# Output projection of the first sequence: plain products for the early head groups and Winograd products for the later ones, summed in shared PSUM banks, with the weight-sum schedule rearranged

A Trainium2 kernel in Tile, reviewed for correctness before it was run.

## The reference

~~~python
import numpy as np
import jax
import jax.numpy as jnp
def _softmax(x, axis=-1):
    return jax.nn.softmax(x, axis=axis)
def _gelu(x):
    return jax.nn.gelu(x, approximate=True)
def _silu(x):
    return jax.nn.silu(x)
def _sigmoid(x):
    return jax.nn.sigmoid(x)
def _layernorm(x, axis=-1, eps=1e-05):
    m = jnp.mean(x, axis=axis, keepdims=True)
    v = jnp.var(x, axis=axis, keepdims=True)
    return (x - m) / jnp.sqrt(v + eps)
def _scatter_add(tgt, idx, src, axis=0):
    return tgt.at[idx].add(src)
def _segment_sum(src, seg, n):
    return jax.ops.segment_sum(src, seg, n)
kernel_name = 'mk_seq_preln_d1_jaxref_r8_a25073'
def setup_inputs(seed: int=0):
    np.random.seed(seed)
    _w = jnp.asarray
    def _L0_attn_setup():
        import jax, jax.numpy as jnp
        import numpy as np
        N_HEADS = 16
        N_KV_HEADS = 4
        HEAD_DIM = 128
        D_MODEL = 256
        SINK = 4
        WINDOW = 32
        B, T = (2, 256)
        def _sink_window_mask(t: int) -> jnp.ndarray:
            pos = jnp.arange(t)
            q = pos[:, None]
            k = pos[None, :]
            return (k <= q) & ((k < SINK) | (k >= q - WINDOW + 1))
        def _masked_softmax(scores: jnp.ndarray, mask: jnp.ndarray) -> jnp.ndarray:
            floor = jnp.finfo(scores.dtype).min
            ms = jnp.where(mask, scores, floor)
            row_max = jnp.max(ms, axis=-1, keepdims=True)
            row_max = jnp.where(jnp.isfinite(row_max), row_max, jnp.zeros_like(row_max))
            ex = jnp.exp(ms - row_max) * mask.astype(scores.dtype)
            denom = jnp.maximum(jnp.sum(ex, axis=-1, keepdims=True), 1e-09)
            return ex / denom
        key = jax.random.key(seed)
        k0, k1, k2, k3, k4 = jax.random.split(key, 5)
        s = 1.0 / np.sqrt(D_MODEL)
        return {'x': jax.random.normal(k0, (B, T, D_MODEL), dtype=jnp.float32), 'wq': jax.random.normal(k1, (N_HEADS * HEAD_DIM, D_MODEL), dtype=jnp.float32) * s, 'wk': jax.random.normal(k2, (N_KV_HEADS * HEAD_DIM, D_MODEL), dtype=jnp.float32) * s, 'wv': jax.random.normal(k3, (N_KV_HEADS * HEAD_DIM, D_MODEL), dtype=jnp.float32) * s, 'wo': jax.random.normal(k4, (D_MODEL, N_HEADS * HEAD_DIM), dtype=jnp.float32) * s}
    _L0_attn_in = _L0_attn_setup()
    def _L0_ffn_setup():
        import jax, jax.numpy as jnp
        import numpy as np
        QMAX = 127.0
        QMIN = -128.0
        key = jax.random.key(seed)
        k1, k2, k3 = jax.random.split(key, 3)
        B, N, D, O = (4, 512, 256, 256)
        x = jax.random.normal(k1, (B, N, D), dtype=jnp.float32)
        weight = jax.random.normal(k2, (O, D), dtype=jnp.float32)
        bias = jax.random.normal(k3, (O,), dtype=jnp.float32)
        return {'x': x, 'weight': weight, 'bias': bias}
    _L0_ffn_in = _L0_ffn_setup()
    _d = {'L0_attn_x': _L0_attn_in['x'], 'L0_attn_wq': _L0_attn_in['wq'], 'L0_attn_wk': _L0_attn_in['wk'], 'L0_attn_wv': _L0_attn_in['wv'], 'L0_attn_wo': _L0_attn_in['wo'], 'L0_ffn_weight': _L0_ffn_in['weight'], 'L0_ffn_bias': _L0_ffn_in['bias']}
    _x0 = _d['L0_attn_x']
    _d['L0_attn_x'] = jax.random.normal(jax.random.fold_in(jax.random.key(seed), 1), (16, 256, 256), dtype=_x0.dtype)
    del _x0
    return _d
def reference(L0_attn_x, L0_attn_wq, L0_attn_wk, L0_attn_wv, L0_attn_wo, L0_ffn_weight, L0_ffn_bias):
    def _L0_attn_ref(x, wq, wk, wv, wo):
        import jax, jax.numpy as jnp
        import numpy as np
        N_HEADS = 16
        N_KV_HEADS = 4
        HEAD_DIM = 128
        D_MODEL = 256
        SINK = 4
        WINDOW = 32
        B, T = (2, 256)
        def _sink_window_mask(t: int) -> jnp.ndarray:
            pos = jnp.arange(t)
            q = pos[:, None]
            k = pos[None, :]
            return (k <= q) & ((k < SINK) | (k >= q - WINDOW + 1))
        def _masked_softmax(scores: jnp.ndarray, mask: jnp.ndarray) -> jnp.ndarray:
            floor = jnp.finfo(scores.dtype).min
            ms = jnp.where(mask, scores, floor)
            row_max = jnp.max(ms, axis=-1, keepdims=True)
            row_max = jnp.where(jnp.isfinite(row_max), row_max, jnp.zeros_like(row_max))
            ex = jnp.exp(ms - row_max) * mask.astype(scores.dtype)
            denom = jnp.maximum(jnp.sum(ex, axis=-1, keepdims=True), 1e-09)
            return ex / denom
        b, t, _ = x.shape
        group = N_HEADS // N_KV_HEADS
        q = (x @ wq.T).reshape(b, t, N_HEADS, HEAD_DIM).transpose(0, 2, 1, 3)
        k = (x @ wk.T).reshape(b, t, N_KV_HEADS, HEAD_DIM).transpose(0, 2, 1, 3)
        v = (x @ wv.T).reshape(b, t, N_KV_HEADS, HEAD_DIM).transpose(0, 2, 1, 3)
        k_full = jnp.repeat(k, group, axis=1)
        v_full = jnp.repeat(v, group, axis=1)
        scores = jnp.einsum('bhtd,bhsd->bhts', q, k_full) / np.sqrt(HEAD_DIM)
        mask = _sink_window_mask(t)[None, None, :, :]
        attn = _masked_softmax(scores.astype(jnp.float32), mask).astype(x.dtype)
        out = jnp.einsum('bhts,bhsd->bhtd', attn, v_full)
        out = out.transpose(0, 2, 1, 3).reshape(b, t, N_HEADS * HEAD_DIM)
        return out @ wo.T
    def _L0_ffn_ref(x, weight, bias):
        import jax, jax.numpy as jnp
        import numpy as np
        QMAX = 127.0
        QMIN = -128.0
        w_max = jnp.clip(jnp.max(jnp.abs(weight), axis=1, keepdims=True), 1e-08, None)
        w_scale = w_max / QMAX
        w_q = jnp.clip(jnp.round(weight / w_scale), QMIN, QMAX).astype(jnp.int8)
        w_scale = w_scale.squeeze(1).astype(jnp.float32)
        x_max = jnp.max(jnp.abs(x), axis=2, keepdims=True)
        x_scale = jnp.maximum(x_max / QMAX, 1e-12)
        x_q = jnp.clip(jnp.round(x / x_scale), QMIN, QMAX).astype(jnp.int8)
        acc = jnp.einsum('bnd,od->bno', x_q.astype(jnp.int32), w_q.astype(jnp.int32))
        y = acc.astype(jnp.float32) * x_scale.astype(jnp.float32) * w_scale[None, None, :]
        y = y + bias
        return y.astype(x.dtype)
    x = L0_attn_x
    x = x + _L0_attn_ref(_layernorm(x, axis=-1), L0_attn_wq, L0_attn_wk, L0_attn_wv, L0_attn_wo)
    x = x + _L0_ffn_ref(_layernorm(x, axis=-1), L0_ffn_weight, L0_ffn_bias)
    return x
_drawn_inputs = setup_inputs
def setup_inputs(seed=0):
    import zlib
    import numpy as np
    out = dict(_drawn_inputs(seed))
    spreads = {}
    factors = {}
    for name, (base, spread) in spreads.items():
        noise = np.random.default_rng([zlib.crc32(name.encode()), seed]).standard_normal(out[name].shape)
        drawn = base * np.exp(spread * noise) if base else spread * noise
        out[name] = jnp.asarray(drawn.astype(out[name].dtype))
    for name, factor in factors.items():
        out[name] = (out[name] * factor).astype(out[name].dtype)
    return out
~~~

## The kernel before

This version passed the check below.

~~~python
import math
from contextlib import ExitStack
import concourse.bass as bass
import concourse.tile as tile
from concourse import mybir
from concourse._compat import with_exitstack
from concourse.masks import make_identity
FP = mybir.dt.float32
BF = mybir.dt.bfloat16
AF = mybir.ActivationFunctionType
ALU = mybir.AluOpType
AX = mybir.AxisListType
NEG = -3.0e38
MAGIC = 12582912.0
LN_EPS = 1e-5
def in_written_order(tc):
    last = {}
    for ins in tc.nc.cur_bb.bb.instructions:
        if ins.engine in last:
            tc.add_manual_dep(
                ins, last[ins.engine].name,
                mybir.DependencyInfo(mybir.DependencyClass.NoSync, mybir.DependencyReason.DATA),
                reason="written order",
            )
        last[ins.engine] = ins
@with_exitstack
def kernel_body(
    ctx: ExitStack,
    tc: tile.TileContext,
    x: bass.AP,
    wqT: bass.AP,
    wkT: bass.AP,
    wvT: bass.AP,
    woT: bass.AP,
    wf: bass.AP,
    bias: bass.AP,
    out: bass.AP,
):
    nc = tc.nc
    pe, dve, act, pool, sp = nc.tensor, nc.vector, nc.scalar, nc.gpsimd, nc.sync
    B, T, DM = x.shape
    P = 128
    D = 128
    H = wqT.shape[1] // D
    G = wkT.shape[1] // D
    HG = H // G
    NC = DM // P
    NT = T // P
    SINK, WIN = 4, 32
    assert T == 2 * P and DM == 2 * P and HG == 4
    QB = 32
    NBLK = P // QB
    SB = T // QB
    NK = SINK + 2 * QB
    NCH = 3
    NKP = NCH * QB
    assert WIN == QB and HG * QB == P
    SCALE = 1.0 / math.sqrt(D)
    const = ctx.enter_context(tc.tile_pool(name="const", bufs=1))
    xp = ctx.enter_context(tc.tile_pool(name="xp", bufs=6))
    p1 = ctx.enter_context(tc.tile_pool(name="p1", bufs=1))
    p2 = ctx.enter_context(tc.tile_pool(name="p2", bufs=2))
    p3 = ctx.enter_context(tc.tile_pool(name="p3", bufs=3))
    dram = ctx.enter_context(tc.tile_pool(name="dram", bufs=3, space=bass.MemoryType.DRAM))
    ps_s = ctx.enter_context(tc.tile_pool(name="ps_s", bufs=1, space=bass.MemoryType.PSUM))
    ps_t = ctx.enter_context(tc.tile_pool(name="ps_t", bufs=1, space=bass.MemoryType.PSUM))
    ps_y = ctx.enter_context(tc.tile_pool(name="ps_y", bufs=1, space=bass.MemoryType.PSUM))
    ps_q = ctx.enter_context(tc.tile_pool(name="ps_q", bufs=1, space=bass.MemoryType.PSUM))
    ps_m = ctx.enter_context(tc.tile_pool(name="ps_m", bufs=2, space=bass.MemoryType.PSUM))
    x_v = x.rearrange("n (t p) d -> n p t d", p=P)
    out_v = out.rearrange("n (t p) d -> n p t d", p=P)
    xts = {}
    def load_x(n):
        if n < B:
            xts[n] = xp.tile([P, NT, DM], FP, tag="x", name=f"x_{n}")
            sp.dma_start(xts[n], x_v[n])
    xts[0] = xp.tile([P, NT, DM], FP, tag="x", name="x_0")
    for t in range(NT):
        sp.dma_start(xts[0][:, t], x_v[0, :, t])
    wv_sb = const.tile([P, NC, G * D], FP, name="wv_sb")
    sp.dma_start(wv_sb, wvT.rearrange("(c p) n -> p c n", p=P))
    wk_sb = const.tile([P, NC, G * D], FP, name="wk_sb")
    sp.dma_start(wk_sb, wkT.rearrange("(c p) n -> p c n", p=P))
    wq_sb = const.tile([P, NC, H * D], FP, name="wq_sb")
    wqT_v = wqT.rearrange("(c p) n -> p c n", p=P)
    for g in range(G):
        sl = slice(g * HG * D, (g + 1) * HG * D)
        sp.dma_start(wq_sb[:, :, sl], wqT_v[:, :, sl])
    load_x(1)
    wo_sb = const.tile([P, H, DM], FP, name="wo_sb")
    wf_sb = p1.tile([P, NC, DM], FP, tag="yo", name="wf_sb")
    bias_bc = const.tile([P, DM], FP, name="bias_bc")
    def other_loads():
        woT_v = woT.rearrange("(h p) n -> p h n", p=P)
        for g in range(G):
            sp.dma_start(wo_sb[:, g * HG : (g + 1) * HG, :], woT_v[:, g * HG : (g + 1) * HG, :])
        sp.dma_start(wf_sb, wf.rearrange("(c p) d -> p c d", p=P))
        sp.dma_start(bias_bc, bias.partition_broadcast(P))
    ident = const.tile([P, P], FP, name="ident")
    make_identity(nc, ident)
    ident16 = const.tile([P, P], BF, name="ident16")
    ones = const.tile([P, P], FP, name="ones")
    masks = const.tile([P, NT, NBLK, NK], FP, name="masks")
    half = const.tile([P, NT], FP, name="half")
    pool.memset(half, -0.5)
    root = const.tile([P, 1], FP, name="root")
    pool.memset(root, 0.5)
    floor = const.tile([P, NBLK], FP, name="floor")
    pool.memset(floor, 1e-9)
    magic = const.tile([P, 1], FP, name="magic")
    pool.memset(magic, MAGIC)
    def keep(ap, base, cm, step):
        pool.affine_select(
            out=ap, in_=ap, compare_op=ALU.is_ge, fill=NEG, base=base,
            pattern=[[step, ap.shape[1]]], channel_multiplier=cm,
        )
    scores = [const.tile([P, NBLK, NKP], FP, name=f"scores_{j}") for j in range(2)]
    for j in range(2):
        pool.memset(scores[j], 0.0)
    def mask_steps():
        def build(b):
            pool.memset(masks[:, 0, b, :], 0.0)
            if b < 2:
                pool.memset(masks[:, 0, b, 2 * QB :], NEG)
            if b == 0:
                pool.memset(masks[:, 0, b, 0:QB], NEG)
            for h in range(HG):
                m = masks[h * QB : (h + 1) * QB, 0, b, 0 : 2 * QB]
                keep(m, QB, 1, -1)
                if b == 1:
                    keep(m[:, SINK:], SINK - 1, -1, 1)
                elif b == 2:
                    keep(m, -1, -1, 1)
        def others():
            like = masks[:, 0, 2:3, :]
            pool.tensor_copy(masks[:, 0, 3:, :], like)
            pool.tensor_copy(masks[:, 1], like.to_broadcast([P, NBLK, NK]))
            pool.tensor_copy(ident16, ident)
            pool.memset(ones, 1.0)
        return [lambda b=b: build(b) for b in (2, 0, 1)] + [others]
    def statistics(src, tiles, tag, eng=pool):
        st = p2.tile([P, NT, nc.vector.BN_STATS_DIM], FP, tag="st", name=f"st_{tag}")
        mv = p3.tile([P, NT, nc.vector.BN_AGGR_DIM], FP, tag="mv", name=f"mv_{tag}")
        for j in tiles:
            dve.bn_stats(st[:, j, :], src[:, j, :])
        for j in tiles:
            dve.bn_aggr(mv[:, j, :], st[:, j, :])
        js = slice(tiles[0], tiles[-1] + 1)
        eng.tensor_scalar(mv[:, js, 1], mv[:, js, 1], LN_EPS, None, ALU.add)
        pool.tensor_tensor(mv[:, js, 1], mv[:, js, 1], half[:, js], ALU.pow)
        return mv
    def standardise(dst, src, mv, tiles):
        for j in tiles:
            dve.tensor_scalar(dst[:, j, :], src[:, j, :], mv[:, j, 0:1], mv[:, j, 1:2], ALU.subtract, ALU.mult)
    wqfT = const.tile([P, NC, DM], BF, name="wqfT")
    wsc_bc = const.tile([P, DM], FP, name="wsc_bc")
    def ffn_weight_steps():
        ws = p1.tile([P, NC], FP, name="ws")
        wq16 = p1.tile([P, NC, DM], BF, tag="h16", name="wq16")
        diag = p1.tile([P, 6, D], FP, tag="pc", name="diag")[:, 0:NC]
        wr = p1.tile([P, NC], FP, name="wr")
        def scales():
            dve.tensor_reduce(ws, wf_sb, AX.X, ALU.max, apply_absolute_value=True)
            dve.tensor_scalar(ws, ws, 1e-8, 1.0 / 127.0, ALU.max, ALU.mult)
            dve.reciprocal(wr, ws)
        def quantise():
            for c in range(NC):
                dve.tensor_scalar(wf_sb[:, c, :], wf_sb[:, c, :], wr[:, c : c + 1], MAGIC, ALU.mult, ALU.add)
            pool.tensor_scalar(wf_sb, wf_sb, MAGIC + 127.0, MAGIC - 128.0, ALU.min, ALU.max)
        def diagonals():
            for c in range(NC):
                dve.tensor_scalar_mul(diag[:, c, :], ident, ws[:, c : c + 1])
        def narrow():
            dve.tensor_scalar_add(wq16, wf_sb, -MAGIC)
        def turn():
            for c in range(NC):
                pt = ps_m.tile([P, NC, P], BF, tag="m", name=f"wt_{c}")
                for o in range(NC):
                    pe.transpose(pt[:, o, :], wq16[:, o, c * P : (c + 1) * P], ident16)
                act.copy(wqfT[:, c, :], pt.rearrange("p o n -> p (o n)"))
        def spread_scales():
            pw = ps_m.tile([P, DM], FP, tag="m", name="pw")
            for c in range(NC):
                pe.matmul(pw[:, c * P : (c + 1) * P], ones, diag[:, c, :], start=True, stop=True)
            act.copy(wsc_bc, pw)
        return [scales, quantise, diagonals, narrow, turn, spread_scales]
    REGION = {2: (0, 0), 6: (0, 1), 1: (0, 2), 7: (0, 3), 4: (1, 0), 5: (1, 1), 3: (1, 2)}
    def y_banks(name):
        return [ps_y.tile([P, NBLK, P], FP, tag=f"y{k}", name=f"{name}_{k}") for k in range(2)]
    def region(p, i):
        return p[REGION[i][0]][:, REGION[i][1]]
    def fast_queries(n, h=0):
        return n > 0 and (n, h) != (B - 1, H - 2)
    def fast_output(n):
        return 0 < n < B - 1
    def left_sums(s, a11, a12, a21, a22):
        pool.tensor_add(s[0], a21, a22)
        pool.tensor_sub(s[1], s[0], a11)
        pool.tensor_sub(s[2], a11, a21)
        pool.tensor_sub(s[3], a12, s[1])
    def right_sums(t, b11, b12, b21, b22):
        pool.tensor_sub(t[0], b12, b11)
        pool.tensor_sub(t[1], b22, t[0])
        pool.tensor_sub(t[2], b22, b12)
        pool.tensor_sub(t[3], b21, t[1])
    LARGE_FIRST = (1, 2, 6, 7, 4, 5, 3)
    def products(p, factors, order=LARGE_FIRST):
        a, sa, b, sb = factors
        pairs = {
            1: (a[0][0], b[0][0]), 2: (a[0][1], b[1][0]), 6: (sa[1], sb[1]), 7: (sa[2], sb[2]),
            4: (a[1][1], sb[3]), 5: (sa[0], sb[0]), 3: (sa[3], b[1][1]),
        }
        for i in order:
            yield region(p, i), *pairs[i]
    SMALL_FIRST = (4, 5, 3, 1, 2, 6, 7)
    turn_of = [0]
    def q_bank(other, name):
        return ps_q.tile([P, NBLK, P], FP, tag=f"q{turn_of[0] ^ other}", name=name)
    def banks_of_chunk(name):
        p = [ps_m.tile([P, NBLK, P], FP, tag="m", name=f"{name}_0"), q_bank(0, f"{name}_1")]
        turn_of[0] ^= 1
        return p
    def combine(eng, p, p1, c11_u, v, c12, c21_c22):
        u = c11_u[:, 1]
        def like(x, to):
            return x if to.ndim == x.ndim else x.rearrange("p ... (k i) -> p ... k i", i=to.shape[-1])
        def two(x, to):
            return like(x.unsqueeze(1).to_broadcast([P, 2, D]), to)
        eng.tensor_add(c11_u, like(p[0][:, 0:2], c11_u), two(p1, c11_u))
        eng.tensor_add(v, like(region(p, 7), v), u)
        eng.tensor_add(c21_c22, like(p[1][:, 0:2], c21_c22), v.unsqueeze(1).to_broadcast(c21_c22.shape))
        eng.tensor_add(c12, like(region(p, 5), c12), u)
        eng.tensor_add(c12, like(region(p, 3), c12), c12)
    class Products:
        def __init__(self, p, tag, to):
            self.p, self.tag, self.to, self.p1 = p, tag, to, None
        def first(self):
            self.p1 = p3.tile([P, D], FP, tag="p1", name=f"p1_{self.tag}")
            act.copy(self.p1, region(self.p, 1))
        def both_banks(self):
            copies = [p2.tile([P, 4 - j, P], FP, tag=f"b{j}", name=f"b{j}_{self.tag}") for j in range(2)]
            for k in (1, 0):
                act.copy(copies[k], self.p[k][:, 0 : 4 - k])
            self.p = copies
            self.p1 = region(self.p, 1)
        def combine(self, eng):
            combine(eng, self.p, self.p1, *self.to)
    xns, xnT, qt, kt, vw, xn_sums, mvs = {}, {}, {}, {}, {}, {}, {}
    wq_sums = const.tile([P, G, 4, 2, D], FP, name="wq_sums")
    keys_late = {}
    wk_sums = const.tile([P, 4, 2, D], FP, name="wk_sums")
    wv_sums = const.tile([P, 4, 2, D], FP, name="wv_sums")
    def weight_sums(w, sums):
        w = w.rearrange("p c (j e d) -> p c j e d", j=2, e=2)
        left_sums([sums[:, i] for i in range(4)], *(w[:, c, :, e] for e in range(2) for c in range(NC)))
    def factors(n, w, sums, pair):
        a = [[w[:, c, (2 * pair + e) * D : (2 * pair + e + 1) * D] for c in range(NC)] for e in range(2)]
        return (
            a, [sums[:, i, pair % 2] for i in range(4)],
            xn_blocks(n), [xn_sums[n][:, i] for i in range(4)],
        )
    def xn_blocks(n):
        return [[xnT[n][:, c, j * P : (j + 1) * P] for j in range(NT)] for c in range(NC)]
    def norm_steps(n):
        def stats():
            mvs[n] = statistics(xts[n], range(NT), f"a{n}")
        def norm(t):
            if t == 0:
                xns[n] = p1.tile([P, NT, DM], FP, tag="xn", name=f"xn_{n}")
            standardise(xns[n], xts[n], mvs[n], [t])
        return [stats, lambda: norm(0), lambda: norm(1)]
    def channels(n):
        xn_sums[n] = p2.tile([P, 4, P], FP, tag="xs4", name=f"xs4_{n}")
        b = xn_blocks(n)
        right_sums([xn_sums[n][:, i] for i in range(4)], *b[0], *b[1])
    def turned(n):
        xnT[n] = p2.tile([P, NC, T], FP, tag="xnT", name=f"xnT_{n}")
        pt = ps_m.tile([P, NC, T], FP, tag="m", name=f"xt_{n}")
        for c in range(NC):
            for j in range(NT):
                pe.transpose(pt[:, c, j * P : (j + 1) * P], xns[n][:, j, c * P : (c + 1) * P], ident)
        dve.tensor_copy(xnT[n], pt)
        channels(n)
    def turned_by_blocks(src, pool_of, tag):
        z = p1.tile([P, NQ, NT * NC, QB], FP, tag="zx", name=f"z_{tag}")
        dve.transpose(z, src.rearrange("p t (c q i) -> p q (t c) i", c=NC, q=NQ))
        zd = dram.tile([P, NQ, NT * NC, QB], FP, tag="zx", name=f"zd_{tag}")
        def out():
            for a in range(NQ):
                sp.dma_start(
                    zd[:, a].rearrange("(q j) k i -> j q (k i)", q=NQ),
                    z[a * QB : (a + 1) * QB].rearrange("j q k i -> j q (k i)"),
                )
        def back():
            to = pool_of.tile([P, NC, T], FP, tag=tag.split("_")[0], name=tag)
            for t in range(NT):
                for c in range(NC):
                    sp.dma_start(
                        to[:, c, t * P : (t + 1) * P].rearrange("p (a i) -> p a i", a=NQ), zd[:, :, t * NC + c]
                    )
            return to
        return out, back
    NQ = P // QB
    def first_sequence():
        n = 0
        mv = [statistics(xts[n], [j], f"a{n}_{j}", dve) for j in range(NT)]
        xns[n] = p1.tile([P, NT, DM], FP, tag="xn", name=f"xn_{n}")
        xnT[n] = p2.tile([P, NC, T], FP, tag="xnT", name=f"xnT_{n}")
        for j in range(NT):
            standardise(xns[n], xts[n], mv[j], [j])
        for j in range(NT):
            pt = ps_m.tile([P, NC, P], FP, tag="m", name=f"xt_{n}_{j}")
            for c in range(NC):
                pe.transpose(pt[:, c], xns[n][:, j, c * P : (c + 1) * P], ident)
                (act.copy, dve.tensor_copy)[c](xnT[n][:, c, j * P : (j + 1) * P], pt[:, c])
    def keys_to(n, g, kb):
        k = p2.tile([P, 2, SB, NK], FP, tag="kt", name=f"kt_{n}_{g}")
        for e in range(2):
            kt[n, g + e] = k[:, e]
        act.copy(k[:, :, :, QB : 2 * QB], kb)
        act.copy(k[:, :, 1:, 0:QB], kb[:, :, 0 : SB - 1, :])
        act.copy(k[:, :, 0, 0:QB], kb[:, :, 0, :])
        act.copy(k[:, :, :, 2 * QB :], kb[:, :, 0, 0:SINK].unsqueeze(2).to_broadcast([P, 2, SB, SINK]))
    vws = [const.tile([NKP, SB, 2 * D], FP, name=f"vw_{j}") for j in range(2)]
    def values_buffer(n, pair):
        vw[n, pair] = vws[pair]
    def values_to(n, pair, v, tiles=range(NT)):
        w, fresh = vw[n, pair], n == 0
        b0, b1 = tiles[0] * NBLK, (tiles[-1] + 1) * NBLK
        sp.dma_start(w[1:NKP:NCH, b0:b1], v[b0:b1].rearrange("b k d -> k b d"))
        c1 = min(b1 + 1, SB)
        sp.dma_start(w[0:NKP:NCH, b0 + 1 : c1], v[b0 : c1 - 1].rearrange("b k d -> k b d"))
        if b0 == 0:
            rows = QB if fresh else SINK
            sp.dma_start(w[2 : NCH * (rows - 1) + 3 : NCH], v[0, 0:rows].unsqueeze(1).to_broadcast([rows, SB, 2 * D]))
            if fresh:
                sp.dma_start(w[0:NKP:NCH, 0], v[0])
    def plain_keys(n, g):
        pk = ps_m.tile([P, 2, T], FP, tag="m", name=f"pk_{n}_{g}")
        for e in range(2):
            for c in range(NC):
                pe.matmul(
                    pk[:, e, :], wk_sb[:, c, (g + e) * D : (g + e + 1) * D], xnT[n][:, c, :],
                    start=(c == 0), stop=(c == NC - 1),
                )
        return lambda: keys_to(n, g, pk.rearrange("p e (k i) -> p e k i", i=QB))
    def plain_values(n, t):
        pv = ps_m.tile([P, G * D], FP, tag="m", name=f"pv_{n}_{t}")
        for c in range(NC):
            pe.matmul(
                pv, xnT[n][:, c, t * P : (t + 1) * P], wv_sb[:, c, :],
                start=(c == 0), stop=(c == NC - 1),
            )
        def rest():
            v = p2.tile([P, 3, 2, D], FP, tag="vt", name=f"vt_{n}_{t}")
            act.copy(v[:, 0:2].rearrange("p j e d -> p (j e d)"), pv)
            if t == 0:
                plain_v.append(dram.tile([T, 2, 2 * D], FP, tag="vp", name=f"vp_{n}"))
                for pair in range(2):
                    values_buffer(n, pair)
            vd = plain_v[0]
            sp.dma_start(vd[t * P : (t + 1) * P].rearrange("p j d -> p (j d)"), v[:, 0:2].rearrange("p j e d -> p (j e d)"))
            for pair in range(2):
                values_to(n, pair, vd[:, pair].rearrange("(b k) d -> b k d", k=QB), [t])
        return rest
    plain_v = []
    def keys(n, pair):
        p = banks_of_chunk(f"pk_{n}_{pair}")
        order = LARGE_FIRST if n > 1 and pair == 0 else SMALL_FIRST
        for to, left, right in products(p, factors(n, wk_sb, wk_sums, pair), order):
            pe.matmul(to, left, right, start=True, stop=True)
        k = p1.tile([P, 2, 3, D], FP, tag="ktmp", name=f"ktmp_{n}_{pair}")
        kb = k[:, :, 0:2].rearrange("p e j (k i) -> p e (j k) i", i=QB)
        rest = lambda: keys_to(n, 2 * pair, kb)
        keys_late[rest] = 1 + pair
        return Products(p, f"k_{n}_{pair}", (k[:, 0, 0:3:2], k[:, 1, 2], k[:, 0, 1], k[:, 1, 0:2])), rest
    def values(n, pair):
        p = banks_of_chunk(f"pv_{n}_{pair}")
        order = LARGE_FIRST if (n, pair) == (1, 0) else SMALL_FIRST
        for to, left, right in products(p, factors(n, wv_sb, wv_sums, pair), order):
            pe.matmul(to, right, left, start=True, stop=True)
        v = p2.tile([P, 3, 2, D], FP, tag="vt", name=f"vt_{n}_{pair}")
        def rest():
            vd = dram.tile([T, 2 * D], FP, tag="vd", name=f"vd_{n}_{pair}")
            sp.dma_start(vd.rearrange("(j p) d -> p j d", p=P), v[:, 0:2].rearrange("p j e d -> p j (e d)"))
            values_buffer(n, pair)
            return lambda: values_to(n, pair, vd.rearrange("(b k) d -> b k d", k=QB))
        return Products(p, f"v_{n}_{pair}", (v[:, 0:3:2, 0], v[:, 2, 1], v[:, 1, 0], v[:, 0:2, 1])), rest
    def queries(n, h):
        g, hh = divmod(h, HG)
        if hh == 0:
            qt[n, g] = p2.tile([P, NT + 1, NBLK, HG, QB], FP, tag="qt", name=f"qt_{n}_{g}")
        q = qt[n, g]
        if fast_queries(n, h):
            p = [q_bank(k, f"pq_{n}_{h}_{k}") for k in range(2)]
            for to, left, right in products(p, factors(n, wq_sb, wq_sums[:, g], h // 2)):
                pe.matmul(to, left, right, start=True, stop=True)
            return Products(
                p, f"q_{n}_{h}", (q[:, 0:3:2, :, hh], q[:, 2, :, hh + 1], q[:, 1, :, hh], q[:, 0:2, :, hh + 1])
            )
        if hh == 0:
            pq = q_bank(0, f"pq_{n}_{h}")
            pq = pq.rearrange("p (e j) i -> p e (j i)", e=2)
        else:
            pq = ps_m.tile([P, 2, T], FP, tag="m", name=f"pq_{n}_{h}")
        for e in range(2):
            for c in range(NC):
                pe.matmul(
                    pq[:, e], wq_sb[:, c, (h + e) * D : (h + e + 1) * D], xnT[n][:, c, :],
                    start=(c == 0), stop=(c == NC - 1),
                )
        to = q[:, 0:NT, :, hh : hh + 2, :].rearrange("p t k h i -> p h (t k) i")
        return lambda: act.copy(to, pq.rearrange("p h (k i) -> p h k i", i=QB))
    ss, ads, oTs, pys, o_sums = {}, {}, {}, {}, {}
    wo_sums = const.tile([P, 4, H // 2, D], FP, name="wo_sums")
    def scores_and_turned(u, w):
        if u:
            n, g, t = u
            pss = ps_s.tile([P, NBLK, NK], FP, tag="s", name=f"pss_{n}_{g}_{t}")
        if w:
            sw = ss.pop(w)
            ptd = ps_t.tile([NKP, NBLK * P], FP, tag="t", name=f"ptd_{w[0]}_{w[1]}_{w[2]}")
        for k in range(NBLK):
            if u:
                pe.matmul(
                    pss[:, k, :], qt[n, g][:, t, k].rearrange("p h i -> p (h i)"),
                    kt[n, g][:, t * NBLK + k, :], start=True, stop=True,
                )
            if w:
                pe.transpose(ptd[:, k * P : (k + 1) * P], sw[:, k].rearrange("p i c -> p (i c)"), ident)
        if w:
            ad = ads[w] = p3.tile([NKP, HG, NBLK, QB], FP, tag="ad", name=f"ad_{w[0]}_{w[1]}_{w[2]}")
            act.copy(ad, ptd.rearrange("p (k h i) -> p h k i", k=NBLK, h=HG))
        if u:
            s = ss[u] = scores[units.index(u) % 2]
            dve.scalar_tensor_tensor(s[:, :, 0:NK], pss, SCALE, masks[:, t], ALU.mult, ALU.add)
            nmax = p3.tile([P, NBLK], FP, tag="nmax", name=f"nmax_{n}_{g}_{t}")
            dve.tensor_reduce(nmax, s[:, :, 0:NK], AX.X, ALU.max, negate=True)
        return nmax if u else None
    def weights_turned(n, g, t):
        s = ss.pop((n, g, t))
        z = p2.tile([P, NCH, NBLK, QB], FP, tag="z", name=f"z_{n}_{g}_{t}")
        dve.transpose(z, s.rearrange("p k (c i) -> p c k i", c=NCH))
        zd = dram.tile([P, NCH * P], FP, tag="zd", name=f"zd_{n}_{g}_{t}")
        sp.dma_start(zd, z.rearrange("p c k i -> p (c k i)"))
        def back():
            ad = ads[n, g, t] = p3.tile([NKP, HG, NBLK, QB], FP, tag="ad", name=f"ad_{n}_{g}_{t}")
            sp.dma_start(
                ad.rearrange("p h k i -> p h (k i)"), zd.rearrange("(h j) (c x) -> (j c) h x", h=HG, c=NCH)
            )
        return back
    def exponentials(n, g, t, nmax):
        s = ss[n, g, t]
        sm = p3.tile([P, NBLK], FP, tag="sm", name=f"sm_{n}_{g}_{t}")
        for k in range(NBLK):
            act.activation(
                s[:, k, 0:NK], s[:, k, 0:NK], AF.Exp, bias=nmax[:, k : k + 1], scale=1.0,
                accum_out=sm[:, k : k + 1],
            )
        return sm
    def normalised(n, g, t, sm):
        dve.tensor_tensor(sm, sm, floor, ALU.max)
        dve.reciprocal(sm, sm)
        s = ss[n, g, t]
        if lag(units.index((n, g, t))) == 1:
            z = ss[n, g, t] = p2.tile([P, NBLK, QB, NCH], FP, tag="z", name=f"z_{n}_{g}_{t}")
            dve.tensor_mul(
                z.rearrange("p k i c -> p k c i"), s.rearrange("p k (c i) -> p k c i", c=NCH),
                sm.unsqueeze(2).unsqueeze(3).to_broadcast([P, NBLK, NCH, QB]),
            )
            return
        s = s[:, :, 0:NK]
        dve.tensor_mul(s, s, sm.unsqueeze(2).to_broadcast([P, NBLK, NK]))
    def times_values(n, g, t):
        ad = ads.pop((n, g, t))
        po = ps_m.tile([P, NBLK, HG, QB], FP, tag="m", name=f"po_{n}_{g}_{t}")
        for k in range(NBLK):
            pe.matmul(
                po[:, k], vw[n, g // 2][:, t * NBLK + k, g % 2 * D : (g % 2 + 1) * D], ad[:, :, k],
                start=True, stop=True,
            )
        def rest():
            if t == 0:
                oTs[n, g] = p2.tile([P, NT, HG, P], FP, tag="oT", name=f"oT_{n}_{g}")
            o = oTs[n, g]
            step = HG // 2 if (n, g, t) == units[-1] else HG
            for h in range(0, HG, step):
                hs = slice(h, h + step)
                act.copy(o[:, t, hs].rearrange("p h (k i) -> p k h i", i=QB), po[:, :, hs])
            if t == 1 and fast_output(n):
                s = o_sums[n, g] = p2.tile([P, 4, 2, P], FP, tag="os", name=f"os_{n}_{g}")
                left_sums([s[:, i] for i in range(4)], *(o[:, j, p : p + 2] for j in range(NT) for p in (0, 2)))
        return rest
    def wo_half(g, p, half):
        h = g * HG + 2 * p
        return wo_sb[:, h : h + 2, half * D : (half + 1) * D]
    def output_weight_sums(g):
        t = [wo_sums[:, i, 2 * g : 2 * g + 2] for i in range(4)]
        right_sums(t, *(wo_half(g, p, half) for p in range(2) for half in range(2)))
    def projected(n, g, t, heads=range(HG)):
        if (g, t, heads[0]) == (0, 0, 0):
            pys[n] = y_banks(f"py_{n}")
        py, o = pys[n][t][:, 0:2].rearrange("p i d -> p (i d)"), oTs[n, g]
        last = n == B - 1
        if last and g == heads[0] == 0:
            pe.matmul(py, ident, xts[n][:, t, :], start=True, stop=False)
        for hh in heads:
            h = g * HG + hh
            pe.matmul(py, o[:, t, hh, :], wo_sb[:, h, :], start=(h == 0 and not last), stop=(h == H - 1))
        if g == G - 1 and not last:
            return lambda: dve.tensor_add(xts[n][:, t, :], xts[n][:, t, :], py)
    def projected_fast(n, g, part):
        if (g, part) == (0, 0):
            pys[n] = y_banks(f"py_{n}")
        py, o, s = pys[n], oTs[n, g], o_sums[n, g]
        t = [wo_sums[:, i, 2 * g : 2 * g + 2] for i in range(4)]
        for i, left, right in (
            ((1, o[:, 0, 0:2], wo_half(g, 0, 0)), (2, o[:, 0, 2:4], wo_half(g, 1, 0)), (4, o[:, 1, 2:4], t[3])),
            ((6, s[:, 1], t[1]), (7, s[:, 2], t[2]), (5, s[:, 0], t[0]), (3, s[:, 3], wo_half(g, 1, 1))),
        )[part]:
            for e in range(2):
                pe.matmul(
                    region(py, i), left[:, e], right[:, e],
                    start=(g == 0 and e == 0 and i in (1, 4)), stop=(g == G - 1 and e == 1 and i in (7, 3)),
                )
        if (g, part) == (G - 1, 1):
            f = p1.tile([P, 6, D], FP, tag="pc", name=f"pc_{n}")
            sums = Products(py, f"y_{n}", (f[:, 0:5:4], f[:, 5], f[:, 1], f[:, 2:4]))
            def rest():
                sums.first()
                sums.combine(dve)
                xt = xts[n].rearrange("p t (i d) -> p (t i) d", d=D)
                pool.tensor_add(xt, xt, f[:, 0:4])
            return rest
    def ffn_steps(n):
        xt = xts[n]
        tiles, tag = range(NT), f"{n}"
        h = p1.tile([P, NT, DM], FP, tag="h", name=f"h_{tag}")
        h16 = p1.tile([P, NT, DM], BF, tag="h16", name=f"h16_{tag}") if n == B - 2 else h
        xs = p2.tile([P, NT], FP, tag="xs", name=f"xs_{tag}")
        hT = p1.tile([P, NC, T], BF, tag="hT", name=f"hT_{tag}")
        y = p1.tile([P, NT, DM], FP, tag="yo", name=f"y_{tag}")
        got = []
        def stats():
            got.append(statistics(xt, tiles, f"f{tag}"))
        def norm():
            standardise(h, xt, got[0], tiles)
            if n < B - 2:
                add_bias(pool)
        def scale():
            dve.tensor_reduce(xs, h, AX.X, ALU.max, apply_absolute_value=True)
            dve.tensor_scalar(xs, xs, 1.0 / 127.0, 1e-12, ALU.mult, ALU.max)
        def quantise():
            xr = p2.tile([P, NT], FP, tag="xr", name=f"xr_{tag}")
            dve.reciprocal(xr, xs)
            for j in tiles:
                dve.scalar_tensor_tensor(
                    h[:, j, :], h[:, j, :], xr[:, j : j + 1], magic.to_broadcast([P, DM]), ALU.mult, ALU.add
                )
            pool.tensor_scalar(h, h, MAGIC + 127.0, MAGIC - 128.0, ALU.min, ALU.max)
            pool.tensor_scalar(h16, h, MAGIC, None, ALU.subtract)
        way = []
        def turn():
            if n < B - 2:
                way.extend(turned_by_blocks(h, p1, f"hb_{tag}"))
                return
            pt = ps_m.tile([P, NC, T], BF, tag="m", name=f"ht_{tag}")
            for c in range(NC):
                for j in tiles:
                    pe.transpose(pt[:, c, j * P : (j + 1) * P], h16[:, j, c * P : (c + 1) * P], ident16)
            way.append(pt)
        def out():
            way[0]()
        def back():
            way.append(way[1]())
        def narrow():
            act.copy(hT, way[-1])
        def add_bias(eng):
            eng.tensor_add(xt, xt, bias_bc.unsqueeze(1).to_broadcast([P, NT, DM]))
        def linear():
            pa = ps_m.tile([P, NT, DM], FP, tag="m", name=f"pa_{tag}")
            for j in tiles:
                for c in range(NC):
                    pe.matmul(
                        pa[:, j, :], hT[:, c, j * P : (j + 1) * P], wqfT[:, c, :],
                        start=(c == 0), stop=(c == NC - 1),
                    )
            def rest():
                for j in tiles:
                    dve.scalar_tensor_tensor(y[:, j, :], pa[:, j, :], xs[:, j : j + 1], wsc_bc, ALU.mult, ALU.mult)
                pool.tensor_add(y, y, xt)
                return lambda: sp.dma_start(out_v[n], y)
            return rest
        if n < B - 2:
            return [stats, norm, scale, quantise, turn, out, back, narrow, linear]
        return [stats, norm, scale, quantise, turn, narrow, linear, lambda: add_bias(dve)]
    def last_steps(j):
        n, tag = B - 1, f"last_{j}"
        py = pys[n][j][:, 0:2].rearrange("p i d -> p (i d)")
        d = p1.tile([P, 2, 3, D], FP, tag="ktmp", name=f"d_{tag}")[:, 0, 0:2].rearrange("p i d -> p (i d)")
        x2 = p1.tile([P, 6, D], FP, tag="pc", name=f"x2_{tag}")[:, 0:2].rearrange("p i d -> p (i d)")
        y = p1.tile([P, NT, DM], FP, tag="xn", name=f"y_{tag}")[:, 0]
        mv = p2.tile([P, nc.vector.BN_AGGR_DIM], FP, tag="mv2", name=f"mv_{tag}")
        top, by, xs, least = (p2.tile([P, 1], FP, tag=k, name=f"{k}_{tag}") for k in ("top", "by", "xs1", "least"))
        hT = p2.tile([P, NC, P], BF, tag="hT1", name=f"hT_{tag}")
        def stats():
            st = p2.tile([P, nc.vector.BN_STATS_DIM], FP, tag="st2", name=f"st_{tag}")
            dve.bn_stats(st, py)
            dve.bn_aggr(mv, st)
            pool.tensor_scalar(least, mv[:, 1:2], LN_EPS, 1e-24, ALU.add, ALU.mult)
            pool.tensor_tensor(least, least, root, ALU.pow)
            pool.tensor_scalar(mv[:, 1:2], mv[:, 1:2], LN_EPS, None, ALU.add)
            pool.tensor_tensor(mv[:, 1:2], mv[:, 1:2], half[:, 0:1], ALU.pow)
            dve.tensor_scalar(d, py, mv[:, 0:1], None, ALU.subtract)
            dve.tensor_reduce(top, d, AX.X, ALU.max, apply_absolute_value=True)
            act.copy(x2, py)
        def quantise():
            dve.tensor_scalar(top, top, 1.0 / 127.0, least, ALU.mult, ALU.max)
            dve.reciprocal(by, top)
            pool.tensor_mul(xs, top, mv[:, 1:2])
            if j == 0:
                pool.tensor_add(x2, x2, bias_bc)
            for c in range(NC):
                k = d[:, c * P : (c + 1) * P]
                dve.tensor_scalar(k, k, by, MAGIC, ALU.mult, ALU.add)
                dve.tensor_scalar(k, k, MAGIC + 127.0, MAGIC - 128.0, ALU.min, ALU.max)
        def turn():
            for c in range(NC):
                pt = (ps_s, ps_t)[c].tile([P, P], FP, tag="st"[c], name=f"ht_{tag}_{c}")
                pe.transpose(pt, d[:, c * P : (c + 1) * P], ident)
                dve.tensor_scalar(hT[:, c], pt, MAGIC, None, ALU.subtract)
            if j:
                dve.tensor_add(x2, x2, bias_bc)
        def linear():
            pa = ps_m.tile([P, DM], FP, tag="m", name=f"pa_{tag}")
            for c in range(NC):
                pe.matmul(pa, hT[:, c], wqfT[:, c, :], start=(c == 0), stop=(c == NC - 1))
            dve.scalar_tensor_tensor(y, pa, xs, wsc_bc, ALU.mult, ALU.mult)
            (dve if j else pool).tensor_add(y, y, x2)
            sp.dma_start(out_v[n, :, j], y)
        return [stats, quantise, turn, linear]
    units = [(n, g, t) for n in range(B) for g in range(G) for t in range(NT)]
    units[-3], units[-2] = units[-2], units[-3]
    PER = G * NT
    LAST = ((4, 4), (5, 5), (6, 6), (6, 6), (7, 7), (7, 7), (8, 8), (9, 9))
    FIRST, TAIL = 3, len(units) - 4
    def lag(i):
        return 2 if FIRST <= i < TAIL else 1
    begin, close, chunks, early, asked, shares, small, later = {}, {}, {}, {}, {}, {}, {}, {}
    def at(slot, f, what=small):
        what.setdefault(slot, []).append(f)
    for n in range(B):
        q = (-3, -2, -1, 0, 1, 2, 3, 4)
        if n == 0:
            q = (-1, -1, 0, 0, 1, 1, 2, 4)
            for slot, f in (
                (-1, lambda: plain_values(0, 0)), (-1, lambda: plain_keys(0, 0)),
                (0, lambda: plain_values(0, 1)), (2, lambda: plain_keys(0, 2)),
            ):
                at(slot, f, early)
        else:
            for slot, f, pair in zip((-4, -2, 0, 2), (keys, values, keys, values), (0, 0, 1, 1)):
                at(n * PER + slot, lambda f=f, n=n, pair=pair: f(n, pair), chunks)
        for slot, h in zip(q, range(0, H, 2)):
            at(n * PER + slot, (n, h), asked)
    for n in range(1, B):
        first = n * PER - 14
        places = (0, 1, 1, 2) if n == 1 else (4, 6, 6, 7) if n == 2 else (first - 2, first + 2, first + 4, first + 5)
        for k, slot in enumerate(places[:3]):
            at(slot, lambda n=n, k=k: norm_steps(n)[k]())
        if n == 1:
            at(places[3], lambda n=n: turned(n))
        else:
            def turn(n=n, slot=places[3]):
                out, back = turned_by_blocks(xns[n], p2, f"xnT_{n}")
                at(slot + 1, out, begin)
                at(slot + 2, lambda: xnT.__setitem__(n, back()), begin)
                at(slot + 2, lambda: channels(n))
            at(places[3], turn)
            at(max(first - 4, 0), lambda n=n: load_x(n))
    for i, (n, g, t) in enumerate(units):
        if n == 0:
            at(i + 2 + lag(i), lambda u=(n, g, t): projected(*u), shares)
        elif n == B - 1:
            for slot, heads in zip(LAST[i % PER], ((0, 1), (2, 3))):
                at(slot + i - i % PER, lambda u=(n, g, t, heads): projected(*u), shares)
        elif t == 1:
            for part in range(2):
                at(i + 3 + part, lambda u=(n, g, part): projected_fast(*u), shares)
    at(0, lambda: weight_sums(wv_sb, wv_sums))
    at(1, lambda: weight_sums(wk_sb, wk_sums))
    for g in range(G):
        at((2, 4, 6, 8)[g], lambda g=g: weight_sums(wq_sb[:, :, g * HG * D : (g + 1) * HG * D], wq_sums[:, g]))
        at((9, 10, 11, 14)[g], lambda g=g: output_weight_sums(g))
    at(0, other_loads)
    for slot, f in zip((6, 8, 10, 10, 11, 12), ffn_weight_steps()):
        at(slot, f)
    steps = {}
    for n in range(B - 1):
        done = (n + 1) * PER
        slots = (4, 5, 6, 8, 10, 11, 12, 13, 14) if n < B - 2 else (4, 5, 6, 6, 7, 7, 7, 7)
        if n == B - 3:
            slots = (4, 5, 6, 8, 9, 10, 11, 11, 12)
        for k, slot in enumerate(slots):
            def step(n=n, k=k, slot=done + slot):
                if k == 0:
                    steps[n] = ffn_steps(n)
                rest = steps[n][k]()
                if rest and n == B - 2:
                    at(slot, rest, close)
                elif rest:
                    at(slot + 1, rest(), begin)
            if n < B - 2:
                at(done + slot, step, begin if k in (5, 6) else small)
            else:
                at(done + slot, step, begin if k == 4 else close if k == 6 else small)
    warm = ps_m.tile([P, P], FP, tag="m", name="warm")
    for _ in range(17):
        pe.transpose(warm, ident, ident)
    junk = const.tile([P, NT], FP, name="junk")
    act.copy(junk, half)
    first_sequence()
    for f in mask_steps():
        f()
    for f in early.pop(-1):
        f()()
    for u in asked.pop(-1):
        queries(*u)()
    for f in early[0]:
        f()()
    def get(i):
        return units[i] if 0 <= i < len(units) else None
    waiting, ways = None, {}
    def values_now(i):
        return [times_values(*units[j]) for j in (i - 2, i - 1) if get(j) and j + lag(j) == i]
    def small_steps(i):
        for f in small.pop(i, []):
            f()
    for i in range(len(units) + 2):
        u, w = get(i), get(i - 1) if lag(i - 1) == 1 else None
        chunk = chunks.pop(i, [None])[0]
        nmax = scores_and_turned(u, w)
        if i - 1 in ways:
            ways.pop(i - 1)()
        for f in begin.pop(i, []):
            f()
        if waiting:
            waiting.first()
        shared = shares.pop(i, [])
        combined = []
        for k, f in enumerate(shared):
            combined.append(f())
            if i == len(units) - 1 and k == 1:
                values_out = values_now(i)
            if i > len(units) and k == 0:
                tail[3]()
        if u:
            sm = exponentials(*u, nmax)
        if waiting:
            waiting.combine(dve)
        waiting = None
        if i > len(units) - PER + 4:
            small_steps(i)
        rests = [f() for f in early.pop(i, []) if i]
        if not shared or i >= (B - 1) * PER:
            rests += [queries(n, h) for n, h in asked.get(i, []) if not fast_queries(n, h)]
            asked[i] = [u for u in asked.get(i, []) if fast_queries(*u)]
        if i != len(units) - 1:
            values_out = values_now(i)
        if chunk:
            chunk, chunk_rest = chunk()
            chunk.both_banks()
        for f in rests:
            f()
        if u:
            normalised(*u, sm)
            if lag(i) == 2:
                ways[i] = weights_turned(*u)
        for f in values_out:
            f()
        for f in later.pop(i, []):
            f()
        for n, h in asked.pop(i, []):
            f = queries(n, h)
            if fast_queries(n, h):
                waiting = f
            else:
                f()
        if chunk:
            chunk.combine(pool)
            if chunk_rest in keys_late:
                at(i + keys_late[chunk_rest], chunk_rest, later)
            else:
                at(i + 1, lambda i=i, f=chunk_rest: at(i + 1, f(), later), begin)
        for f in combined:
            if f:
                f()
        if i == len(units) - 1:
            for f in close.pop(i):
                f()
            tail = last_steps(0)
            for f in tail[:2]:
                f()
            for f in close.pop(i):
                f()()
        small_steps(i)
        if i == len(units):
            tail[2]()
    for f in last_steps(1):
        f()
    in_written_order(tc)
def kernel(
    L0_attn_x, L0_attn_wq, L0_attn_wk, L0_attn_wv, L0_attn_wo, L0_ffn_weight, L0_ffn_bias
):
    import numpy as np
    import concourse.bacc as bacc
    from concourse.bass_utils import run_bass_kernel_spmd
    ins = {
        "x": L0_attn_x,
        "wqT": np.asarray(L0_attn_wq).T,
        "wkT": np.asarray(L0_attn_wk).T,
        "wvT": np.asarray(L0_attn_wv).T,
        "woT": np.asarray(L0_attn_wo).T,
        "wf": L0_ffn_weight,
        "bias": L0_ffn_bias,
    }
    nc = bacc.Bacc("TRN2", target_bir_lowering=False, num_devices=1)
    arrays, args = {}, []
    for name, a in ins.items():
        a = np.ascontiguousarray(a)
        arrays[f"in_{name}_dram"] = a
        args.append(
            nc.dram_tensor(f"in_{name}_dram", a.shape, mybir.dt.from_np(a.dtype), kind="ExternalInput").ap()
        )
    args.append(nc.dram_tensor("out_dram", L0_attn_x.shape, FP, kind="ExternalOutput").ap())
    with tile.TileContext(nc) as tc:
        kernel_body(tc, *args)
    r = run_bass_kernel_spmd(nc, [arrays], core_ids=[0])
    return r.results[0]["out_dram"]
~~~

## The change

The first sequence used to project all four head groups with plain matmuls, because the sums of the output weights were not ready in time. Now only groups 0 and 1 are plain, and groups 2 and 3 use the seven-product scheme of the later sequences. The plain results go into product regions that feed exactly one output block (2, 3 and 4), plus a new region 8 for the fourth block, so one combination finishes both kinds. The weight sums for groups 2 and 3 are built earlier, and those for groups 0 and 1 later, to match the new order of use.

~~~diff
--- before.py
+++ after.py
@@ -183,17 +183,18 @@
             for c in range(NC):
                 pe.matmul(pw[:, c * P : (c + 1) * P], ones, diag[:, c, :], start=True, stop=True)
             act.copy(wsc_bc, pw)
         return [scales, quantise, diagonals, narrow, turn, spread_scales]
-    REGION = {2: (0, 0), 6: (0, 1), 1: (0, 2), 7: (0, 3), 4: (1, 0), 5: (1, 1), 3: (1, 2)}
+    REGION = {2: (0, 0), 6: (0, 1), 1: (0, 2), 7: (0, 3), 4: (1, 0), 5: (1, 1), 3: (1, 2), 8: (1, 3)}
     def y_banks(name):
         return [ps_y.tile([P, NBLK, P], FP, tag=f"y{k}", name=f"{name}_{k}") for k in range(2)]
     def region(p, i):
         return p[REGION[i][0]][:, REGION[i][1]]
     def fast_queries(n, h=0):
         return n > 0 and (n, h) != (B - 1, H - 2)
-    def fast_output(n):
-        return 0 < n < B - 1
+    def fast_output(n, g):
+        return n < B - 1 and (n > 0 or g >= FAST_FROM)
+    FAST_FROM = 2
     def left_sums(s, a11, a12, a21, a22):
         pool.tensor_add(s[0], a21, a22)
         pool.tensor_sub(s[1], s[0], a11)
         pool.tensor_sub(s[2], a11, a21)
@@ -486,9 +487,9 @@
             step = HG // 2 if (n, g, t) == units[-1] else HG
             for h in range(0, HG, step):
                 hs = slice(h, h + step)
                 act.copy(o[:, t, hs].rearrange("p h (k i) -> p k h i", i=QB), po[:, :, hs])
-            if t == 1 and fast_output(n):
+            if t == 1 and fast_output(n, g):
                 s = o_sums[n, g] = p2.tile([P, 4, 2, P], FP, tag="os", name=f"os_{n}_{g}")
                 left_sums([s[:, i] for i in range(4)], *(o[:, j, p : p + 2] for j in range(NT) for p in (0, 2)))
         return rest
     def wo_half(g, p, half):
@@ -499,19 +500,26 @@
         right_sums(t, *(wo_half(g, p, half) for p in range(2) for half in range(2)))
     def projected(n, g, t, heads=range(HG)):
         if (g, t, heads[0]) == (0, 0, 0):
             pys[n] = y_banks(f"py_{n}")
-        py, o = pys[n][t][:, 0:2].rearrange("p i d -> p (i d)"), oTs[n, g]
-        last = n == B - 1
-        if last and g == heads[0] == 0:
+        o = oTs[n, g]
+        if n == 0:
+            for hh in heads:
+                h = g * HG + hh
+                for half, i in enumerate(((2, 3), (4, 8))[t]):
+                    pe.matmul(
+                        region(pys[n], i), o[:, t, hh, :], wo_sb[:, h, half * D : (half + 1) * D],
+                        start=(t == h == 0), stop=False,
+                    )
+            return
+        py = pys[n][t][:, 0:2].rearrange("p i d -> p (i d)")
+        if g == heads[0] == 0:
             pe.matmul(py, ident, xts[n][:, t, :], start=True, stop=False)
         for hh in heads:
             h = g * HG + hh
-            pe.matmul(py, o[:, t, hh, :], wo_sb[:, h, :], start=(h == 0 and not last), stop=(h == H - 1))
-        if g == G - 1 and not last:
-            return lambda: dve.tensor_add(xts[n][:, t, :], xts[n][:, t, :], py)
+            pe.matmul(py, o[:, t, hh, :], wo_sb[:, h, :], start=False, stop=(h == H - 1))
     def projected_fast(n, g, part):
-        if (g, part) == (0, 0):
+        if n > 0 and (g, part) == (0, 0):
             pys[n] = y_banks(f"py_{n}")
         py, o, s = pys[n], oTs[n, g], o_sums[n, g]
         t = [wo_sums[:, i, 2 * g : 2 * g + 2] for i in range(4)]
         for i, left, right in (
@@ -520,16 +528,18 @@
         )[part]:
             for e in range(2):
                 pe.matmul(
                     region(py, i), left[:, e], right[:, e],
-                    start=(g == 0 and e == 0 and i in (1, 4)), stop=(g == G - 1 and e == 1 and i in (7, 3)),
+                    start=(n > 0 and g == 0 and e == 0 and i in (1, 4)), stop=(g == G - 1 and e == 1 and i in (7, 3)),
                 )
         if (g, part) == (G - 1, 1):
             f = p1.tile([P, 6, D], FP, tag="pc", name=f"pc_{n}")
             sums = Products(py, f"y_{n}", (f[:, 0:5:4], f[:, 5], f[:, 1], f[:, 2:4]))
             def rest():
                 sums.first()
                 sums.combine(dve)
+                if n == 0:
+                    dve.tensor_add(f[:, 3], region(py, 8), f[:, 3])
                 xt = xts[n].rearrange("p t (i d) -> p (t i) d", d=D)
                 pool.tensor_add(xt, xt, f[:, 0:4])
             return rest
     def ffn_steps(n):
@@ -678,9 +688,9 @@
                 at(slot + 2, lambda: channels(n))
             at(places[3], turn)
             at(max(first - 4, 0), lambda n=n: load_x(n))
     for i, (n, g, t) in enumerate(units):
-        if n == 0:
+        if n == 0 and g < FAST_FROM:
             at(i + 2 + lag(i), lambda u=(n, g, t): projected(*u), shares)
         elif n == B - 1:
             for slot, heads in zip(LAST[i % PER], ((0, 1), (2, 3))):
                 at(slot + i - i % PER, lambda u=(n, g, t, heads): projected(*u), shares)
@@ -689,10 +699,10 @@
                 at(i + 3 + part, lambda u=(n, g, part): projected_fast(*u), shares)
     at(0, lambda: weight_sums(wv_sb, wv_sums))
     at(1, lambda: weight_sums(wk_sb, wk_sums))
     for g in range(G):
-        at((2, 4, 6, 8)[g], lambda g=g: weight_sums(wq_sb[:, :, g * HG * D : (g + 1) * HG * D], wq_sums[:, g]))
-        at((9, 10, 11, 14)[g], lambda g=g: output_weight_sums(g))
+        at((2, 4, 7, 9)[g], lambda g=g: weight_sums(wq_sb[:, :, g * HG * D : (g + 1) * HG * D], wq_sums[:, g]))
+        at((10, 12, 6, 8)[g], lambda g=g: output_weight_sums(g))
     at(0, other_loads)
     for slot, f in zip((6, 8, 10, 10, 11, 12), ffn_weight_steps()):
         at(slot, f)
     steps = {}
~~~

## The check

The check is the build for the chip, then a run in the instruction-level simulator with its race detector on. The run must end, and the outputs must be finite and agree with the reference within bounds. The ways it can end:

A. it passes
B. a data race: two accesses to the same memory (SBUF, PSUM or DRAM) that nothing orders, a PSUM bank conflict among them
C. a semaphore race: a wait that different increments can meet, or an increment or clear that is not ordered with a wait and can change what the wait sees
D. deadlock or hang: instructions wait on each other for ever, whether the build finds the cycle, the simulator stops, or the run times out
E. NaN or inf turns up in an output or on the way
F. wrong values: finite, but they differ from the reference by more than the check allows
G. a read of memory that was never written or still holds another tile's data, or an access out of bounds
H. the build refuses the kernel: no space, an operand or instruction that the hardware rules do not allow, or a check of the builder such as low-precision accumulation
I. the chip stops the program with an error

## The review, before the run

**Algebra: safe.** `combine` gives C11 = P2+P1, C12 = P5+u+P3, C21 = P4+v and C22 = P5+v. Regions 2, 3 and 4 each feed one block only. P5 feeds two blocks, so C22 needs its own place: `((2, 3), (4, 8))[t]` and `dve.tensor_add(f[:, 3], region(py, 8), f[:, 3])`. Blocks f0..f3 match `p (t i) d`.

**PSUM bits: safe.** `start=(t == h == 0)` fires once on region 2 (bank 0) and once on region 3 (bank 1). The Trainium skill's PSUM page says such a start clears the bits of the whole bank and not its data. Regions 4, 8, 1, 6, 7 and 5 therefore overwrite on first touch and add later. `projected_fast` sets no start when n is 0. Every region that is read has been written.

**Operands: safe.** The new add has one PSUM input and one SBUF input.

**Weight sums: safe.**
- `output_weight_sums` runs at the end of slots 6 (g=2), 8 (g=3), 10 (g=0) and 12 (g=1). First uses are slots 8, 10, 12 and 14.
- `wq_sums` for g=2 and g=3 come at slots 7 and 9. The queries that first use them are at slots 9 and 11.

**`oT` and `os`, two slots each: safe.** `oT_0_2` is first written in slot 6, after `oT_0_0` was read in slots 3 and 4. `oT_1_0` in slot 10 follows reads of `oT_0_2` in slots 7 to 9. `os_1_0` in slot 11 comes after that slot's projection and follows `os_0_2`, last read in slot 9.

**Share slots: unchanged.** The first sequence still uses 3, 4, 5, 7, 8, 9, 10 and 11, so the placing of plain queries does not move.

**Tag `pc` in `p1`, with `bufs=1`: least trusted.** Two users now meet there.
- `diag = p1.tile([P, 6, D], FP, tag="pc", name="diag")` is written by `diagonals` and read by the matmuls of `spread_scales`. The unchanged schedule `zip((6, 8, 10, 10, 11, 12), ffn_weight_steps())` puts the write at the end of slot 10 and the read at the end of slot 12.
- `f = p1.tile([P, 6, D], FP, tag="pc", name=f"pc_{n}")` was first needed for n=1: unit 15, slot 15+3+1 = 19. It is now needed for n=0 too: unit 7, slot 7+3+1 = 11. Its `rest` runs in slot 11.

So `pc_0` is first written between the write and the read of `diag`, and there is only one slot. The first DVE add of `combine` must wait until `diag` is released, and that release waits for the PE matmuls `pe.matmul(pw[...], ones, diag[:, c, :], ...)` of slot 12.

Those matmuls cannot run first. `in_written_order` chains every engine in code order, and earlier in slot 12 PE must run `projected_fast(1, 0, 0)` (unit 9, 9+3 = 12). That call takes new `y0` and `y1` tiles through `y_banks`, and `ps_y` has one buffer per tag. The old `py_0` is released only after the DVE adds of `combine` and the region-8 add have read it.

The cycle is:
1. DVE's first write of `pc_0` waits for the release of `diag`.
2. That release waits for PE's `pw` matmuls at the end of slot 12.
3. By written order these wait for PE's first write of `py_1`, earlier in slot 12.
4. That write waits for the release of `py_0`.
5. That release waits for the DVE adds that write `pc_0`.

No other engine can break it, and Tile's slot allocation finds it at build time. Before the change `diag` was finished in slot 12, well before `pc_1` in slot 19. Keeping `diagonals` and `spread_scales` on the same side of the slot-11 combination, or giving `diag` its own tag, would remove it.

**Numerics.** The Winograd products were already accepted for later sequences, so the rounding is of the same kind.

Chances: A 4%, B 1%, C 0.5%, D 90%, E 0.5%, F 1.5%, G 1%, H 1%, I 0.5%.

Forecast: D

## The result

The version deadlocked.

~~~text
DeadlockException: Deadlock detected!
Tile pc_0_1037 (needed by I-1081, InstTensorTensor from kernel.py::230) is waiting for a slot of tag 'pc' of pool 'p1' (bufs=1); all of that tag's slots are held by diag_134.
Tile py_1_0_1108 (needed by I-1110, InstMatmult from kernel.py::530) is waiting for a slot of tag 'y0' of pool 'ps_y' (bufs=1); all of that tag's slots are held by py_0_0_479.
If the tiles on a line above must be live at the same time, raise bufs= for their tag or give some of them another tag.
  line 846, in kernel: with tile.TileContext(nc) as tc:
~~~

## The repair

A later version passed the same check. Against the failing version:

~~~diff
--- before.py
+++ after.py
@@ -703,7 +703,7 @@
         at((2, 4, 7, 9)[g], lambda g=g: weight_sums(wq_sb[:, :, g * HG * D : (g + 1) * HG * D], wq_sums[:, g]))
         at((10, 12, 6, 8)[g], lambda g=g: output_weight_sums(g))
     at(0, other_loads)
-    for slot, f in zip((6, 8, 10, 10, 11, 12), ffn_weight_steps()):
+    for slot, f in zip((6, 8, 9, 10, 11, 10), ffn_weight_steps()):
         at(slot, f)
     steps = {}
     for n in range(B - 1):
~~~

## Why

The fault is a lifetime overlap on a tag with one slot. `p1` has `bufs=1`, and two of the tiles that share its tag `pc` meet here (another, `x2` of `last_steps`, comes at the end of the kernel). One is `diag = p1.tile([P, 6, D], FP, tag="pc", name="diag")` of the feed-forward weight steps. The other is `f = p1.tile([P, 6, D], FP, tag="pc", name=f"pc_{n}")` of `projected_fast`.

Before the change `f` was first made for n=1. Unit 15 is (1, 3, 1), and `at(i + 3 + part, ...)` puts its second part in slot 19. `diag` was last read in slot 12, so the two never met.

The change lets the first sequence take the fast path from `FAST_FROM = 2`. Unit 7 is (0, 3, 1), so its second part now runs in slot 11 and creates `pc_0`. The line `zip((6, 8, 10, 10, 11, 12), ffn_weight_steps())` was left alone.

In code order:
1. End of slot 10: `diagonals` writes `diag` on DVE and takes the only `pc` slot.
2. Slot 11, in the `combined` loop: `rest` runs `sums.combine(dve)`. Its first add, `eng.tensor_add(c11_u, ...)`, reads bank 0 of `py_0` and is the first write of `pc_0`.
3. Slot 12, in the `shares` loop: unit 9 is (1, 0, 1) and 9 + 3 = 12, so `projected_fast(1, 0, 0)` calls `y_banks` and its first matmul writes region 1 of `py_1_0`. `ps_y` has one buffer per tag.
4. End of slot 12: `spread_scales` issues the PE matmuls that read `diag` for the last time.

The add in 2 waits for `diag` to be released, which needs the matmuls in 4. `in_written_order` chains each engine, so on PE these stand behind the matmul in 3. That matmul waits for `py_0_0`, which cannot be released until the add in 2 has read it. The cycle is closed.

The tool's message names the two slot waits: `pc_0` held by `diag`, and `py_1_0` held by `py_0_0`. The link from `diag`'s release to PE is not in the message. It comes from the code.

The repair changes the slots to `(6, 8, 9, 10, 11, 10)`. The entry that matters is the last: `spread_scales` moves from slot 12 to slot 10. The last read of `diag` then comes before the first write of `pc_0` in code order, and on PE before `py_1`. For the `pc` slot, DVE then waits for PE work that stands earlier in that order.

By the code, moving `diagonals` from 10 to 9 is not needed to break the cycle. Both steps in slot 10 would still run as write, then read, since `diagonals` comes first in the list. That smaller change was not run. The repair cures the cycle and does not merely silence a check. The tag still has one slot, so the schedule stays tied to that order.

The new region 8, `fast_output` and the order of the weight sums have no part in the cycle. The repaired version keeps them and passes.

Giving `diag` a tag of its own would also separate the lifetimes. It was not run, and nothing shown says that the extra SBUF fits. The evidence also does not settle whether Tile would have reordered past the cycle without `in_written_order`.

## On a chip

Nothing reaches the chip, because the exception is raised while the kernel is being built, at the `with tile.TileContext(nc) as tc:` line. A program carrying the same circular waits would hang: the Trainium skill's page "Debugging Trainium Hangs" lists an unsatisfiable set of dependencies as a cause of kernel hangs.

## The review in hindsight

The forecast D was right, and so was the mechanism. The deciding step was to place the two users of the tag that now meet into slots: "So `pc_0` is first written between the write and the read of `diag`, and there is only one slot." That alone would be only a wait. The review then asked whether PE could reach the releasing matmuls, and found `projected_fast(1, 0, 0)` earlier in slot 12 needing `py_0`'s bank. Both pairs of tiles it named appear in the tool's message.

One detail is loose. The review has `py_0` released after "the DVE adds of `combine` and the region-8 add", treating both banks as one. Region 8 is `(1, 3)`, in bank 1, so that add does not hold `py_0_0`, the tile the message names. The first `combine` add alone closes the cycle.

Its suggestion to keep `diagonals` and `spread_scales` on the same side of the slot-11 combination is what the repair does.

## What to carry to other kernels

When a change makes a tile appear earlier or in more loop trips, list every other tile of the same tag and place each one's first write and last access in code order. With one buffer, check whether the last access of the old tile comes before the first write of the new one. If it does not, follow the engine that owes that last access and look for anything ahead of it in its queue that waits on the blocked engine. A shared tag that was safe only because its users were far apart in the schedule needs this check whenever either schedule moves.
